# A change to a kernel

A Trainium2 kernel in raw Bass. Each change is traced through the code before it is run; then its result is given, and at the end why.

## The inputs

From the reference program:

~~~python
kernel_name = 'mk_adj_preln_d4_adj_r2_66bd62'
~~~

The reference program's inputs, by name, type and shape:

~~~text
x: float32 [8, 1024, 64]
adj: float32 [1024, 1024]
L0_gnn_embedding: float32 [1024, 16]
L0_gnn_weight: float32 [16, 3, 64, 64]
L0_gnn_bias: float32 [16, 64]
L1_gnn_W: float32 [64, 64]
L2_gnn_Wh: float32 [8, 64, 128]
L2_gnn_bh: float32 [8, 128]
L2_gnn_W_out: float32 [1024, 64]
L2_gnn_b_out: float32 [64]
L3_gnn_net_params: float32 [8192]
~~~

## The kernel

This version passes the check below. Parts that the changes do not touch are left out, as marked.

~~~python
from contextlib import ExitStack, contextmanager
import concourse.bass as bass
from concourse import mybir
F32 = mybir.dt.float32
F32R = mybir.dt.float32r
ALU = mybir.AluOpType
ACT = mybir.ActivationFunctionType
AX = mybir.AxisListType
P = 128
NEG_INF = -1e16
EPS = 1e-5
SLOPE = 0.01
def wait_apart(eng, sem, value):
    eng.wait_ge(sem, value)
    eng.nop(nofuse=True)
class Count:
    def __init__(self, sem):
        self.sem, self.value = sem, 0
    def add(self, instruction):
# ... lines 20 to 28 left out
def build_kernel(nc, x, adj, emb, l0_w, l0_b, l1_w, wh, bh, w_out, b_out, l3_w, out):
    B, N, C = x.shape
    D, K, _, O = l0_w.shape
    H, _, HID = wh.shape
    T = N // P
    BC = B * C
    HN = N // 2
    G2 = 2 * C
    assert BC == HN == 512 and G2 == P and HID == P and K == 3
    with ExitStack() as whole:
# ... lines 39 to 53 left out
        w_heads = sb("w_heads", [P, H, HID + 2 + O])
        m_pair = sb("m_pair", [P, H, 2, P], F32R)
# ... lines 56 to 61 left out
        class LayerNorm:
# ... lines 63 to 79 left out
            def vector(self, v, res_ready=None):
                G = T * B // self.CHUNKS
                def centre(k):
# ... lines 83 to 85 left out
                    nc.vector.tensor_reduce(total, self.groups(res, k), AX.X, ALU.add).then_inc(self.total_ok, 1)
# ... lines 87 to 156 left out
        def prepare(high, low):
            with ExitStack() as ctx:
# ... lines 159 to 167 left out
                m_zeroed, loaded, adj_in, zeroed, ident_ok, consts, pe_done, act_done, dve_done = sems(
# ... lines 169 to 175 left out
                def _(sp):
# ... lines 177 to 183 left out
                    for k in range(2):
                        sp.dma_start(w_heads[k * C:(k + 1) * C, :, 0:HID], wh.rearrange("h c d -> c h d")).then_inc(loaded, 16)
                    sp.dma_start(w_heads[:, :, HID + 2:], w_out.rearrange("(h d) o -> d h o", d=P)).then_inc(loaded, 16)
                    sp.dma_start(b_proj[:], b_out.partition_broadcast(P)).then_inc(loaded, 16)
                    sp.wait_ge(zeroed, 4)
# ... lines 189 to 199 left out
                def _(pool):
                    for tile in (ident, fold, bd1, bd3):
                        nc.gpsimd.memset(tile[:], 0.0).then_inc(zeroed, 1)
# ... lines 203 to 205 left out
                    pool.wait_ge(zeroed, 4)
# ... lines 207 to 242 left out
                def _(pe):
# ... lines 244 to 246 left out
                    nc.tensor.transpose(pb[:, 0:H], bh_rows[:], ident[0:H, 0:H]).then_inc(pe_done, 1)
# ... lines 248 to 257 left out
                def _(v):
                    ln.vector(v, lambda k: v.wait_ge(x_in[k], 16 * PER_CHUNK))
                    for k in range(2):
                        ks = slice(k * C, (k + 1) * C)
                        v.wait_ge(act_done, 5 + 3 * k)
                        nc.vector.tensor_tensor(m_pair[ks, :, 1, ks], m_ps[ks].rearrange("p (h m) -> p h m", h=H)[:, :, ks],
                                                m_pair[ks, :, 0, ks].bitcast(F32), ALU.subtract).then_inc(dve_done, 1)
# ... lines 265 to 285 left out
        def graph_product(tag, v_high, v_low, finish, degrees=False, unrolled=False):
            with ExitStack() as ctx:
# ... lines 288 to 294 left out
                staged, turned_ok, high_ok, low_ok, sum_ok, sum_used = sems(
# ... lines 296 to 314 left out
                def _(pe):
                    def turn(t, u):
                        pe.wait_ge(staged, t + 1)
                        for m in range(T):
                            ins = nc.tensor.transpose(turned[2 * u + m // 4][:, (m % 4) * P:(m % 4 + 1) * P],
                                                      rows[:, u, m * P:(m + 1) * P], ident[:])
                            if m % 4 == 3:
                                ins.then_inc(turned_ok, 1)
                    def multiply(t, u, half):
                        pe.wait_ge(low_ok, 2 * t + half + 1)
                        for m in range(4 * half, 4 * half + 4):
                            mt = slice(m * P, (m + 1) * P)
                            vh = v_high[:, m].rearrange("p b c -> p (b c)")
                            vl = v_low[:, m].rearrange("p b c -> p (b c)")
                            nc.tensor.matmul(total[u][:], cols_h[:, u, mt], vh, start=(m == 0), stop=False)
                            nc.tensor.matmul(total[u][:], cols_h[:, u, mt], vl, start=False, stop=False)
                            ins = nc.tensor.matmul(total[u][:], cols_l[:, u, mt], vh, start=False, stop=(m == T - 1))
                        if half:
                            ins.then_inc(sum_ok, 1)
# ... lines 334 to 351 left out
                def _(a):
# ... lines 353 to 356 left out
                    def split_high(t, u):
                        for half in range(2):
                            cs = slice(half * HN, (half + 1) * HN)
                            a.wait_ge(turned_ok, 2 * t + half + 1)
# ... lines 361 to 405 left out
        class Finish:
            sync = None
            credits = ()
            def turn(self, pe, t, u):
                pass
# ... lines 411 to 440 left out
        class Mix(Finish):
# ... lines 442 to 454 left out
            def turn(self, pe, t, u):
                if self.scaled is None:
                    pe.wait_ge(self.sum_used, t + 2)
                else:
                    pe.wait_ge(self.node_ok, t + 1)
                for k in range(4):
                    ks = slice(k * P, (k + 1) * P)
                    ins = nc.tensor.transpose(self.mixed[0][:, ks], self.node[:, u, ks], ident[:])
                ins.then_inc(self.feat_ps, 1)
# ... lines 464 to 475 left out
            def scalar_late(self, a, t, u):
                a.wait_ge(self.feat_ps, t + 1)
                nc.scalar.activation(self.feat[:, u], self.mixed[0][:], ACT.Copy).then_inc(self.feat_ok, 1)
                if self.end == "split":
                    a.wait_ge(self.part, t + 1)
# ... lines 481 to 492 left out
            def vector_late(self, v, t, u):
                if self.end == "split":
                    v.wait_ge(self.last_ok, t + 1)
                    nc.vector.tensor_tensor(row(self.low, t), self.last[:, u], row(self.high, t).bitcast(F32),
                                            ALU.subtract).then_inc(self.part, 1)
# ... lines 498 to 512 left out
        class MixNorm(Mix):
# ... lines 514 to 524 left out
            def centre(self, v, t):
                total, mean = self.stat[:, t, 0], self.stat[:, t, 1]
                v.wait_ge(self.mix_used, t + 2)
                nc.vector.tensor_reduce(total, res[:, t], AX.X, ALU.add).then_inc(self.total_ok, 1)
# ... lines 529 to 533 left out
            def variance(self, v, t):
                v.wait_ge(self.squared, t + 1)
                nc.vector.tensor_reduce(self.stat[:, t, 2], self.square[:, t % 2], AX.X, ALU.add).then_inc(self.var_ok, 1)
# ... lines 537 to 556 left out
            def normalise(self, a, t):
                a.wait_ge(self.centred, t + 1)
                if t >= 2:
                    a.wait_ge(self.var_ok, t - 1)
                nc.scalar.activation(self.square[:, t % 2], act[:, t], ACT.Square).then_inc(self.squared, 1)
# ... lines 562 to 581 left out
        def node_weights(y1, y2):
            with ExitStack() as ctx:
# ... lines 584 to 600 left out
                early, late = ([tile[:, k].rearrange("p (b d o) -> p b d o", b=2, d=D // 4) for tile in prod]
# ... lines 602 to 622 left out
                def _(a):
# ... lines 624 to 630 left out
                    def split_high(t, u, which):
                        src, dst = ((turned_a, feat_h), (turned_b, feat_b))[which]
                        for half in range(2):
                            a.wait_ge(turned_ok, 4 * t + 2 * which + half + 1)
# ... lines 635 to 673 left out
                def _(pe):
                    def turn(node, turned):
                        for b in range(B):
                            ins = nc.tensor.transpose(turned[:, b * P:(b + 1) * P],
                                                      node[:, b].rearrange("p k c -> p (k c)"), ident[:])
                            if b % 4 == 3:
                                ins.then_inc(turned_ok, 1)
# ... lines 681 to 728 left out
                def _(pool):
# ... lines 730 to 735 left out
                    with pool.Fori(0, T // 2) as i:
                        for u in range(2):
                            t = 2 * i + u
                            for pair in range(4):
                                before = 4 * (4 * t + pair)
                                wait_apart(pool, scaled_ok, UNITS * t + 2 * pair + 4)
                                nc.gpsimd.tensor_tensor(tree[:], scaled[:, pair % 2, 0], scaled[:, pair % 2, 1],
                                                        ALU.add).then_inc(tree_steps, 1)
# ... lines 744 to 750 left out
                                nc.gpsimd.tensor_tensor(tree[:, 2], acc[:, pair % 2, 0], acc[:, pair % 2, 1],
                                                        ALU.add).then_inc(tree_steps, 1)
                                wait_apart(pool, tree_steps, before + 4)
                                nc.gpsimd.tensor_tensor(res[:, t, 2 * pair:2 * pair + 2], tree[:, 0], tree[:, 2],
                                                        ALU.add).then_inc(pair_ok, 1)
                                wait_apart(pool, pair_ok, 4 * t + pair + 3)
                @block.vector
                def _(v):
# ... lines 759 to 775 left out
                    nc.vector.tensor_tensor(res[:], res[:], turned_b[:, 0:T * O].rearrange("p (t c) -> p t c", t=T)
                                            .unsqueeze(2).to_broadcast([P, T, B, C]), ALU.add).then_inc(bias_ok, 1)
# ... lines 778 to 789 left out
                    with done.over(v, T // 2, 2 * UNITS * (DV - 1)) as i:
                        for u in range(2):
                            t = 2 * i + u
                            v.wait_ge(emb_ok, t + 1)
                            for pair in range(4):
# ... lines 795 to 797 left out
                                for half in range(2):
                                    unit = 2 * pair + half
                                    v.wait_ge(prod_ok, UNITS * t + unit + 1)
                                    for d in range(DV):
# ... lines 802 to 816 left out
                                        if d < DV - 1:
                                            done.add(ins)
# ... lines 819 to 822 left out
        class Attention:
            def __init__(self, ctx, tag, passes_in_flight, by_rows=False):
# ... lines 825 to 843 left out
                (self.s_ok, self.s_used, self.zero_ok, self.masked_ok, self.exp_ok,
                 self.turned_ok, self.turned_used, self.av_ok, self.av_used, self.rinv_ok, self.misc_ok,
                 self.misc_used, self.start_ok) = sems(ctx, *(f"{n}{tag}" for n in (
                     "s_ok", "s_used", "zero_ok", "masked_ok", "exp_ok", "turned_ok", "turned_used",
                     "av_ok", "av_used", "rinv_ok", "misc_ok", "misc_used", "start_ok")))
            def begin(self, v, *more):
                credits = (self.s_used, self.s_used, self.turned_used, self.turned_used, self.exp_ok, self.av_ok,
                           self.misc_used, *more)
# ... lines 852 to 868 left out
            def scores_by_rows(self, pe, slot, xx, j, g):
                pe.wait_ge(self.s_used, g + 1)
                js = slice(j * P, (j + 1) * P)
                for n, (x, v) in enumerate(((self.xx_h, self.v_h), (self.xx_l, self.v_h), (self.xx_h, self.v_l))):
                    for half in range(2):
                        rows = slice(half * C, (half + 1) * C)
                        ins = nc.tensor.matmul(self.s_ps[j % 2][:, half * HN:(half + 1) * HN], x[rows, xx, js],
                                               v[rows, slot], start=(n == 0), stop=(n == 2))
                ins.then_inc(self.s_ok, 1)
            def turn(self, pe, j, g):
                pe.wait_ge(self.exp_ok, g + 2)
                for k in range(2):
                    pe.wait_ge(self.turned_used, 2 * g + k + 1)
                    for m in range(4):
                        c = (4 * k + m) * P
                        ins = nc.tensor.transpose(self.turned[k][:, m * P:(m + 1) * P],
                                                  self.score[:, j % 4, c:c + P], ident[:])
                    ins.then_inc(self.turned_ok, 1)
            def mix_values(self, pe, slot, half, quarter, n, g_last):
                if quarter == 0:
                    pe.wait_ge(self.turned_used, 2 * g_last + 4)
                    pe.wait_ge(self.av_used, n + 1)
                for m in (2 * quarter, 2 * quarter + 1):
# ... lines 892 to 894 left out
                if quarter == 3:
                    ins.then_inc(self.av_ok, 1)
            def multiply(self, v, j, g):
                v.wait_ge(self.s_ok, g + 1)
                nc.vector.tensor_tensor(self.score[:, j % 4, :], self.s_ps[j % 2][:], adjs[:, j, :], ALU.mult)\
                    .then_inc(self.s_used, 1)
            def find_zeros(self, v, j, g):
                v.wait_ge(self.s_used, g + 3)
                nc.vector.tensor_scalar(self.zero[:, j % 2, :], self.score[:, j % 4, :], 0.0, -NEG_INF,
                                        ALU.is_equal, ALU.mult).then_inc(self.zero_ok, 1)
            def mask(self, v, slot, j, g):
                wait_apart(v, self.zero_ok, g + 1)
                nc.vector.tensor_tensor_reduce(self.score[:, j % 4, :], self.score[:, j % 4, :],
                                               self.zero[:, j % 2, :], 1.0, 3.0e38, ALU.add, ALU.min,
                                               self.low[:, slot, j:j + 1]).then_inc(self.masked_ok, 1)
            def invert(self, v, slot, half, exps):
                v.wait_ge(self.exp_ok, exps + 1)
                hs = slice(4 * half, 4 * half + 4)
                nc.vector.reciprocal(self.rinv[:, slot, hs], self.sums[:, slot, hs]).then_inc(self.rinv_ok, 1)
            def exponents(self, a, slot, j, g):
                a.wait_ge(self.masked_ok, g + 1)
                nc.scalar.activation(self.score[:, j % 4, :], self.score[:, j % 4, :], ACT.Exp, scale=-1.0,
                                     bias=self.low[:, slot, j:j + 1],
                                     accum_out=self.sums[:, slot, j:j + 1]).then_inc(self.exp_ok, 1)
            def keep_turned(self, a, j, g, sums_done):
                for k in range(2):
                    if j % 4 == 0 and k == 0:
                        a.wait_ge(self.av_ok, sums_done + 1)
                    a.wait_ge(self.turned_ok, 2 * g + k + 1)
                    nc.scalar.activation(
                        self.prob_t[:, j // 4, 4 * k:4 * k + 4, (j % 4) * P:(j % 4 + 1) * P],
                        self.turned[k][:].rearrange("p (m n) -> p m n", m=4), ACT.Copy)\
                        .then_inc(self.turned_used, 1)
        def heads(proj):
            with ExitStack() as ctx:
# ... lines 930 to 933 left out
                m_now = sb("m_now", [P, 2, P], F32R, ctx=ctx)
                w_now = sb("w_now", [P, 2, HID + 2 + O], ctx=ctx)
                cat = sb("cat", [P, N], ctx=ctx)
                o_norm = sb("o_norm", [P, 2, HN], ctx=ctx)
                rinv_rows = sb("rinv_rows", [P, 2, HN], ctx=ctx)
                rinv_line = nc.dram_tensor("rinv_line", (2, HN), F32, kind="Internal").ap()
                positive = sb("positive", [P, HN], ctx=ctx)
                part = sb("part", [P, HN], ctx=ctx)
                (batch_ok, values_ok, m_ok, w_ok, xx_high, v_high, cat_ok, proj_ok, zeroed) = sems(
                    ctx, "batch_ok", "values_ok", "m_ok", "w_ok", "xx_high", "v_high", "cat_ok",
                    "proj_ok", "zeroed_h")
                line_ok = sems(ctx, "line_ok0", "line_ok1")
                rows_ok = sems(ctx, "rows_ok0", "rows_ok1")
                block = ctx.enter_context(nc.Block())
# ... lines 948 to 954 stand in the diff
                    with eng.Fori(0, LOOPED) as i:
                        yield i, False
                    yield TURNING, True
                    yield H // 2 - 1, False
                def base(b, i, s, turning):
                    start = 3 + PER_BATCH * b
                    if isinstance(i, int):
                        return start + 2 * USES * i + ((USES + 1) * s if turning else 2 * (i > TURNING) + USES * s)
                    return start + 2 * USES * i + USES * s
                def late(use, turning):
                    return use + 1 if turning and use > V else use
                def halves(k):
                    return slice(k * HN, (k + 1) * HN)
                def turn_x(pe, use, k, count):
                    pe.wait_ge(batch_ok, count)
                    pe.wait_ge(misc_used, use + 1)
                    for m in range(4):
                        ins = nc.tensor.transpose(misc[:, m * P:(m + 1) * P],
                                                  batch_x[:, 4 * k + m].rearrange("p k c -> p (k c)"), ident[:])
                    ins.then_inc(misc_ok, 1)
                def make_v(pe, use, xx, count):
                    pe.wait_ge(m_ok, count)
                    pe.wait_ge(misc_used, use + 1)
                    nc.tensor.matmul(misc[:], m_now[:, 0], keys_h[:, xx], start=True, stop=False)
                    nc.tensor.matmul(misc[:], m_now[:, 1], keys_h[:, xx], start=False, stop=False)
                    nc.tensor.matmul(misc[:], m_now[:, 0], keys_l[:, xx], start=False, stop=True).then_inc(misc_ok, 1)
                def head_out(pe, slot, p, use, half):
                    pe.wait_ge(w_ok, p + 1)
                    pe.wait_ge(att.av_used, 2 * p + half + 1)
                    pe.wait_ge(misc_used, use + 1)
                    nc.tensor.matmul(misc[:], w_now[:, slot, 0:HID], o_norm[:, half], start=True, stop=True)\
                        .then_inc(misc_ok, 1)
                def project(pe, p, use, w):
                    pe.wait_ge(cat_ok, 2 * p + 2)
                    pe.wait_ge(misc_used, use + 1)
                    for k in range(2):
                        ins = nc.tensor.matmul(misc[k * C:(k + 1) * C, :], w, cat[:, halves(k)], start=True,
                                               stop=True, skip_group_check=True)
                    ins.then_inc(misc_ok, 1)
                def spread(sp, slot, half, inverted, used, count):
                    wait_apart(sp, att.rinv_ok, inverted)
                    wait_apart(sp, att.av_used, used)
                    sp.dma_start(rinv_line[half].rearrange("(n j) -> n j", j=4),
                                 att.rinv[:, slot, 4 * half:4 * half + 4]).then_inc(line_ok[half], 16)
                    wait_apart(sp, line_ok[half], 16 * count)
                    sp.dma_start(rinv_rows[:, half], rinv_line[half].partition_broadcast(P)).then_inc(rows_ok[half], 16)
# ... lines 1001 to 1023 stand in the diff
                        for s in range(2):
# ... lines 1025 to 1053 stand in the diff
                            b = 2 * pair + c
                            for i, turning in pairs(pe):
                                head_pair(b, c, i, turning, isinstance(i, int) and i == H // 2 - 1)
                    p, at = PASSES, 3 + PER_BATCH * B
                    for quarter in range(4):
                        att.mix_values(pe, 1, 1, quarter, 2 * p, T * p - 1)
                    for half in range(2):
                        head_out(pe, 1, p, at + half, half)
                    project(pe, p, at + 2, w_now[:, 1, HID + 2:])
                def split_x(a, slot, k):
                    ks = slice(k * C, (k + 1) * C)
                    nc.scalar.activation(att.xx_h[:, slot, halves(k)], misc[:], ACT.Copy)
                    nc.scalar.activation(keys_h[ks, slot], misc[ks], ACT.Copy).then_inc(xx_high, 1)
                def v_part(a, use, slot):
                    a.wait_ge(misc_ok, use + 1)
                    nc.scalar.activation(att.v_h[:, slot], misc[:], ACT.Copy, scale=-1.0).then_inc(v_high, 1)
                def add_bias(a, slot, p, use, half):
                    if half:
                        a.wait_ge(cat_ok, 2 * p + 1)
                    a.wait_ge(misc_ok, use + 1)
                    nc.scalar.activation(cat[:, halves(half)], misc[:], ACT.Identity, bias=w_now[:, slot, HID:HID + 1],
                                         scale=SLOPE)
                    nc.scalar.activation(positive[:], misc[:], ACT.Relu, bias=w_now[:, slot, HID + 1:HID + 2],
                                         scale=1.0 - SLOPE).then_inc(misc_used, 1)
                def keep_part(a, p, use):
                    a.wait_ge(proj_ok, p + 1)
                    a.wait_ge(misc_ok, use + 1)
                    nc.scalar.activation(part[:].rearrange("p (j n) -> p j n", j=4),
                                         misc[:].rearrange("p (n j) -> p j n", j=4), ACT.Copy).then_inc(misc_used, 1)
                @block.scalar
                def _(a):
                    for k in range(2):
                        a.wait_ge(misc_ok, k + 1)
# ... lines 1087 to 1113 stand in the diff
                    keep_part(a, p, at + 2)
                def leaky(pool, use, half):
                    wait_apart(pool, misc_used, use + 2)
                    nc.gpsimd.tensor_tensor(cat[:, halves(half)], cat[:, halves(half)], positive[:], ALU.add)\
                        .then_inc(cat_ok, 1)
                def stage_x(b):
                    nc.gpsimd.tensor_copy(batch_x[:, :, 0], act[:, :, b, :])
                    nc.gpsimd.tensor_copy(batch_x[:, :, 1], act[:, :, b, :]).then_inc(batch_ok, 1)
                @block.gpsimd
                def _(pool):
                    stage_x(0)
                    nc.gpsimd.tensor_copy(m_now[:], m_pair[:, 0]).then_inc(m_ok, 1)
                    att.begin_gpsimd(pool)
                    pool.wait_ge(misc_ok, 2)
                    stage_x(1)
                    pool.wait_ge(misc_ok, 3)
# ... lines 1130 to 1162 stand in the diff
                    for half in range(2):
                        leaky(pool, at + half, half)
                    pool.wait_ge(misc_used, at + 4)
                    pool.wait_ge(proj_ok, p + 1)
                    nc.gpsimd.tensor_tensor(proj[:, B, :], proj[:, B, :], part[:], ALU.add).then_inc(proj_ok, 1)
                def low_x(v, slot, k):
                    ks = slice(k * C, (k + 1) * C)
                    nc.vector.tensor_tensor(att.xx_l[:, slot, halves(k)], misc[:],
                                            att.xx_h[:, slot, halves(k)].bitcast(F32), ALU.subtract)
                    nc.vector.tensor_tensor(keys_l[ks, slot], misc[ks], keys_h[ks, slot].bitcast(F32),
                                            ALU.subtract).then_inc(misc_used, 1)
                def low_v(v, count, slot):
                    v.wait_ge(v_high, count)
                    nc.vector.scalar_tensor_tensor(out=att.v_l[:, slot], in0=misc[:], scalar=-1.0,
                                                   in1=att.v_h[:, slot].bitcast(F32), op0=ALU.mult,
# ... lines 1178 to 1184 stand in the diff
                        .then_inc(att.av_used, 1)
                @block.vector
                def _(v):
                    att.begin(v)
                    for k in range(2):
# ... lines 1190 to 1221 stand in the diff
            with ExitStack() as ctx:
                att = Attention(ctx, "o", 2, by_rows=True)
                g_now = sb("g_now", [P, HN], ctx=ctx)
                o_sb = sb("o_sb", [P, HN], ctx=ctx)
                y = sb("y", [P, 2, 4, C], ctx=ctx)
                slope = sb("slope", [P, 4, C], ctx=ctx)
                above = sb("above", [P, 4, C], ctx=ctx)
                spread = sb("spread", [P, 2, P], F32R, ctx=ctx)
                g_ok, spread_ok, v_high, v_ok, y_steps, y_done, added = sems(
                    ctx, "g_ok", "spread_ok", "v_high_o", "v_ok", "y_steps", "y_done", "added")
                block = ctx.enter_context(nc.Block())
                misc, misc_ok, misc_used = att.misc, att.misc_ok, att.misc_used
# ... lines 1234 to 1247 left out
                def finish(pool, p, use, half):
                    n = 2 * p + half
                    wait_apart(pool, misc_used, use + 2)
                    nc.gpsimd.tensor_tensor(y[:, half], y[:, half], b_proj[:].unsqueeze(1).to_broadcast([P, 4, C]),
                                            ALU.add).then_inc(y_steps, 1)
# ... lines 1253 to 1257 left out
                    nc.gpsimd.tensor_tensor(proj[:, p, 4 * C * half:4 * C * (half + 1)]
                                            .rearrange("p (m c) -> p m c", m=4), slope[:], above[:], ALU.add)\
# ... lines 1260 to 1262 left out
                def _(pool):
                    nc.gpsimd.tensor_copy(g_now[:], proj[:, 1, :]).then_inc(g_ok, 1)
# ... lines 1265 to 1269 left out
                    pool.wait_ge(misc_ok, 5)
                    pool.wait_ge(v_ok, 1)
                    nc.gpsimd.tensor_copy(g_now[:], proj[:, 2, :]).then_inc(g_ok, 1)
                    pool.wait_ge(g_ok, 2)
                    low_keys(pool, 1, 2)
                    with pool.Fori(0, B // 2) as i:
                        for s in range(2):
                            p = 2 * i + s
                            finish(pool, p, base(p) + OUT[0], 0)
                            wait_apart(pool, misc_ok, base(p) + VALUES + 1)
                            wait_apart(pool, v_ok, p + 2)
                            nc.gpsimd.tensor_copy(g_now[:], proj[:, (p + 2) % B + 1, :]).then_inc(g_ok, 1)
# ... lines 1282 to 1286 left out
                def spread_x(pe, use, k, part, slot):
                    pe.wait_ge(misc_used, use + 1)
                    nc.tensor.matmul(misc[:], spread[:, k], part[:, slot], start=True, stop=True).then_inc(misc_ok, 1)
                def turn_values(pe, use, count):
                    pe.wait_ge(g_ok, count)
                    pe.wait_ge(misc_used, use + 1)
                    for m in range(4):
                        ins = nc.tensor.transpose(misc[:, m * P:(m + 1) * P], g_now[:, m * P:(m + 1) * P], ident[:])
                    ins.then_inc(misc_ok, 1)
                def turn_out(pe, p, use, half):
                    pe.wait_ge(misc_used, use + 1)
# ... lines 1298 to 1301 left out
                    ins.then_inc(misc_ok, 1)
                @block.tensor
                def _(pe):
# ... lines 1305 to 1311 left out
                    pe.wait_ge(misc_used, 5)
                    for j in range(3):
                        att.scores_by_rows(pe, 0, 0, j, j)
                    pe.wait_ge(att.start_ok, 5)
                    with pe.Fori(0, B // 2) as i:
                        for s in range(2):
                            p = 2 * i + s
                            at = base(p)
                            for j in range(T):
                                g = T * p + j
                                if j < 5:
                                    if j == 1:
                                        pe.wait_ge(misc_used, at)
                                    att.scores_by_rows(pe, s, s, j + 3, g + 3)
                                else:
                                    if j == 5:
                                        pe.wait_ge(misc_used, at + LOW[0] + 2)
                                    att.scores_by_rows(pe, 1 - s, 1 - s, j - 5, g + 3)
                                att.turn(pe, j, g)
                                for quarter in (j % 4 - 1, j % 4) if j % 2 else ():
                                    if j < 4:
                                        att.mix_values(pe, 1 - s, 1, quarter, 2 * p, T * p - 1)
                                    else:
                                        if quarter == 0:
                                            pe.wait_ge(misc_used, at + 1)
                                        att.mix_values(pe, s, 0, quarter, 2 * p + 1, T * p + 3)
# ... lines 1338 to 1340 left out
                                elif j in (1, 4):
                                    pe.wait_ge(v_ok, p + 2)
                                    spread_x(pe, at + LOW[j // 4], j // 4, att.v_l, 1 - s)
                                elif j in (2, 6):
                                    turn_out(pe, p, at + OUT[j // 4], j // 4)
                                elif j == 5:
# ... lines 1347 to 1349 left out
                    for quarter in range(4):
                        att.mix_values(pe, 1, 1, quarter, 2 * p, T * p - 1)
                    turn_out(pe, p, at + 1, 1)
                def x_part(a, use, tile, slot, k):
                    a.wait_ge(misc_ok, use + 1)
                    nc.scalar.activation(tile[:, slot, halves(k)], misc[:], ACT.Copy, scale=-1.0).then_inc(misc_used, 1)
# ... lines 1356 to 1358 left out
                def keep_values(a, use, slot):
                    a.wait_ge(misc_ok, use + 1)
                    nc.scalar.activation(att.values[:, slot].rearrange("p (a m) c -> p m a c", a=2),
                                         misc[:].rearrange("p (m a c) -> p m a c", m=4, a=2),
                                         ACT.Copy).then_inc(misc_used, 1)
# ... lines 1364 to 1367 left out
                def _(a):
                    keys_high(a, 0, 1)
                    for k in range(2):
                        ks, other = slice(k * C, (k + 1) * C), slice((1 - k) * C, (2 - k) * C)
                        nc.scalar.activation(spread[ks, k], fold[ks], ACT.Copy).then_inc(spread_ok, 1)
                        nc.scalar.activation(spread[other, k], fold[other], ACT.Copy, scale=0.0).then_inc(spread_ok, 1)
# ... lines 1374 to 1380 left out
                    with a.Fori(0, B // 2) as i:
                        for s in range(2):
                            p = 2 * i + s
                            at = base(p)
                            for j in range(T):
# ... lines 1386 to 1394 left out
                                if j == 1:
                                    a.wait_ge(misc_ok, at)
                                    keep_sum(a, 2 * p - 1)
                                elif j == 5:
                                    a.wait_ge(misc_ok, at + OUT[0] + 1)
# ... lines 1400 to 1403 left out
                    a.wait_ge(misc_ok, at)
                    keep_sum(a, 2 * p - 1)
                    a.wait_ge(misc_ok, at + 1)
                    keep_sum(a, 2 * p)
                @block.vector
                def _(v):
                    att.begin(v)
                    def scale_out(p, use, slot, half):
                        rinv = att.rinv[:, slot, 4 * half:4 * half + 4]
                        v.wait_ge(misc_ok, use + 1)
                        v.wait_ge(att.rinv_ok, 2 * p + 1)
                        v.wait_ge(y_done, 2 * p + half + 1)
                        nc.vector.tensor_tensor(y[:, half], misc[:, 0:4 * C].rearrange("p (m c) -> p m c", m=4),
                                                rinv.unsqueeze(2).to_broadcast([P, 4, C]), ALU.mult)\
                            .then_inc(misc_used, 1)
# ... lines 1419 to 1464 left out
        with ExitStack() as ctx:
            proj = sb("proj", [P, 1 + B, HN], ctx=ctx)
# ... lines 1467 to 1488 left out
~~~

## The check

Each version is built for the chip and then run in the instruction-level simulator with its race detector on. The run must end, and the outputs must be finite and agree with the reference within bounds. A version can fail by a data race, a semaphore race, a deadlock, NaN or inf, wrong values, a read of memory that it has not written, or a refusal by the build. The simulator fills memory that was never written with NaN and refuses most reads of bytes that still belong to an earlier tile.

## Change 1, to the kernel above

~~~diff
--- before.py
+++ after.py
@@ -948,7 +948,7 @@
                 misc, misc_ok, misc_used = att.misc, att.misc_ok, att.misc_used
                 PASSES = B * H
                 USES = 4
-                CAT, V, PROJ = (0, 2), 1, 3
+                V, CAT, PROJ = 0, (1, 2), 3
                 PER_BATCH = 2 + USES * H
                 LOOPED, TURNING = H // 2 - 2, H // 2 - 2
                 def pairs(eng):
@@ -1001,23 +1001,20 @@
                 @block.sync
                 def _(sp):
                     sp.wait_ge(att.start_ok, 5)
-                    sp.wait_ge(zeroed, 2)
                     with sp.Fori(0, PASSES // 2) as i:
                         for s in range(2):
                             p = 2 * i + s
-                            spread(sp, 1 - s, 1, 2 * p + 1, 2 * p + 1, p + 1)
-                            spread(sp, s, 0, 2 * p + 2, 2 * p + 1, p + 1)
-                    p = PASSES
-                    spread(sp, 1, 1, 2 * p + 1, 2 * p + 1, p + 1)
-                    sp.wait_ge(rows_ok[0], 16 * p + 1)
-                    sp.wait_ge(rows_ok[1], 16 * p + 16)
+                            for half in range(2):
+                                spread(sp, s, half, 2 * p + half + 1, 2 * p + half + 1, p + 1)
+                    for half in range(2):
+                        sp.wait_ge(rows_ok[half], 16 * PASSES + 1)
                 @block.tensor
                 def _(pe):
                     for k in range(2):
                         turn_x(pe, k, k, 1)
                     make_v(pe, 2, 0, 1)
                     pe.wait_ge(misc_used, 4)
-                    for j in range(3):
+                    for j in range(4):
                         att.scores_by_rows(pe, 0, 0, j, j)
                     pe.wait_ge(att.start_ok, 5)
                     def head_pair(b, c, i, turning, last):
@@ -1025,29 +1022,37 @@
                             p = H * b + 2 * i + s
                             at = base(b, i, s, turning)
                             xx_next = 1 - c if s and last else c
-                            for j in range(T):
-                                g = T * p + j
-                                if j < 5:
-                                    att.scores_by_rows(pe, s, c, j + 3, g + 3)
-                                else:
-                                    if j == 5:
-                                        pe.wait_ge(misc_used, at + V + 2)
-                                    att.scores_by_rows(pe, 1 - s, xx_next, j - 5, g + 3)
-                                att.turn(pe, j, g)
-                                for quarter in (j % 4 - 1, j % 4) if j % 2 else ():
-                                    if j < 4:
+                            for q in range(4):
+                                j = 2 * q
+                                att.turn(pe, j, T * p + j)
+                                for t in (j + 4, j + 5):
+                                    if q < 2:
+                                        att.scores_by_rows(pe, s, c, t, T * p + t)
+                                    else:
+                                        if t == T:
+                                            pe.wait_ge(misc_used, at + V + 2)
+                                        att.scores_by_rows(pe, 1 - s, xx_next, t - T, T * p + t)
+                                if q == 0:
+                                    make_v(pe, at + V, xx_next, p + 2)
+                                elif turning and q == 1:
+                                    turn_x(pe, at + V + 1, s, b + 2)
+                                elif turning and q == 2:
+                                    head_out(pe, 1 - s, p, at + late(CAT[0], turning), 0)
+                                elif not turning and q == 3:
+                                    project(pe, p, at + PROJ, w_now[:, 1 - s, HID + 2:])
+                                elif not turning:
+                                    head_out(pe, 1 - s, p, at + CAT[q - 1], q - 1)
+                                att.turn(pe, j + 1, T * p + j + 1)
+                                for quarter in (j % 4, j % 4 + 1):
+                                    if q < 2:
                                         att.mix_values(pe, 1 - s, 1, quarter, 2 * p, T * p - 1)
                                     else:
                                         if quarter == 0:
                                             pe.wait_ge(values_ok, p + 1)
                                         att.mix_values(pe, s, 0, quarter, 2 * p + 1, T * p + 3)
-                                if j in (0, 5):
-                                    head_out(pe, 1 - s, p, at + late(CAT[j // 5], turning), j // 5)
-                                elif j == 2:
-                                    make_v(pe, at + V, xx_next, p + 2)
-                                elif j == 3 and turning:
-                                    turn_x(pe, at + V + 1, s, b + 2)
-                                if j == 7:
+                                if turning and q == 2:
+                                    head_out(pe, 1 - s, p, at + late(CAT[1], turning), 1)
+                                elif turning and q == 3:
                                     project(pe, p, at + late(PROJ, turning), w_now[:, 1 - s, HID + 2:])
                     with pe.Fori(0, B // 2) as pair:
                         for c in range(2):
@@ -1087,27 +1092,38 @@
                         split_x(a, 0, k)
                     v_part(a, 2, 0)
                     a.wait_ge(att.start_ok, 5)
-                    att.exponents(a, 0, 0, 0)
+                    for j in range(2):
+                        att.exponents(a, 0, j, j)
                     with a.Fori(0, B) as b:
                         for i, turning in pairs(a):
                             for s in range(2):
                                 p = H * b + 2 * i + s
                                 at = base(b, i, s, turning)
-                                for j in range(T):
+                                for q in range(4):
+                                    j = 2 * q
                                     g = T * p + j
-                                    if j == 3:
+                                    att.keep_turned(a, j, g, 2 * p + j // 4)
+                                    att.exponents(a, s if q < 3 else 1 - s, (j + 2) % T, g + 2)
+                                    if q == 0:
                                         v_part(a, at + V, 1 - s)
-                                    if j == 4 and turning:
+                                    elif turning and q == 1:
                                         wait_apart(a, misc_ok, at + V + 2)
                                         split_x(a, (b + 1) % 2, s)
-                                    if j in (1, 7):
-                                        add_bias(a, 1 - s, p, at + late(CAT[j // 7], turning), j // 7)
-                                    if j == 2:
+                                    elif turning and q == 2:
+                                        add_bias(a, 1 - s, p, at + late(CAT[0], turning), 0)
+                                    elif not turning and q == 3:
+                                        keep_part(a, p, at + PROJ)
+                                    elif not turning:
+                                        add_bias(a, 1 - s, p, at + CAT[q - 1], q - 1)
+                                    att.keep_turned(a, j + 1, g + 1, 2 * p + j // 4)
+                                    att.exponents(a, s if q < 3 else 1 - s, (j + 3) % T, g + 3)
+                                    if q == 1:
                                         nc.scalar.activation(att.values[:, s], act[:, :, b, :], ACT.Copy)\
                                             .then_inc(values_ok, 1)
-                                    att.exponents(a, s if j < T - 1 else 1 - s, (j + 1) % T, g + 1)
-                                    att.keep_turned(a, j, g, 2 * p + j // 4)
-                                keep_part(a, p, at + late(PROJ, turning))
+                                    if turning and q == 2:
+                                        add_bias(a, 1 - s, p, at + late(CAT[1], turning), 1)
+                                    elif turning and q == 3:
+                                        keep_part(a, p, at + late(PROJ, turning))
                     p, at = PASSES, 3 + PER_BATCH * B
                     for half in range(2):
                         add_bias(a, 1, p, at + half, half)
@@ -1130,33 +1146,27 @@
                     nc.gpsimd.tensor_copy(m_now[:], m_pair[:, 1]).then_inc(m_ok, 1)
                     nc.gpsimd.memset(part[:], 0.0)
                     nc.gpsimd.memset(proj[:], 0.0).then_inc(zeroed, 1)
-                    nc.gpsimd.memset(rinv_rows[:, 1], 1.0).then_inc(zeroed, 1)
-                    nc.gpsimd.memset(rinv_rows[:, 0], 1.0).then_inc(rows_ok[0], 1)
+                    for half in range(2):
+                        nc.gpsimd.memset(rinv_rows[:, half], 1.0).then_inc(rows_ok[half], 1)
                     nc.gpsimd.tensor_copy(w_now[:, 1], w_heads[:, H - 1, :]).then_inc(w_ok, 1)
-                    pool.wait_ge(zeroed, 2)
+                    pool.wait_ge(zeroed, 1)
                     with pool.Fori(0, B) as b:
                         for i, turning in pairs(pool):
                             for s in range(2):
                                 p = H * b + 2 * i + s
                                 at = base(b, i, s, turning)
-                                for j in range(2, T + 2):
-                                    if j == 2:
-                                        wait_apart(pool, misc_used, at + 1)
-                                        nc.gpsimd.tensor_copy(w_now[:, s], w_heads[:, (2 * i + s) % H, :])\
-                                            .then_inc(w_ok, 1)
-                                    if j == 3:
-                                        slot = (H * b + 2 * i + s + H - 2) // H
-                                        nc.gpsimd.tensor_tensor(proj[:, slot, :], proj[:, slot, :], part[:], ALU.add)\
-                                            .then_inc(proj_ok, 1)
-                                    if j in (4, 9):
-                                        leaky(pool, at + late(CAT[j // 8], turning), j // 8)
-                                    if j == 7:
-                                        wait_apart(pool, misc_ok, at + V + 1)
-                                        nc.gpsimd.tensor_copy(m_now[:], m_pair[:, (2 * i + s + 2) % H])\
-                                            .then_inc(m_ok, 1)
-                                    if j == 8 and turning and s:
-                                        wait_apart(pool, misc_ok, at + V + 2)
-                                        stage_x((b + 2) % B)
+                                wait_apart(pool, misc_used, at + 1)
+                                nc.gpsimd.tensor_copy(w_now[:, s], w_heads[:, (2 * i + s) % H, :]).then_inc(w_ok, 1)
+                                slot = (H * b + 2 * i + s + H - 2) // H
+                                nc.gpsimd.tensor_tensor(proj[:, slot, :], proj[:, slot, :], part[:], ALU.add)\
+                                    .then_inc(proj_ok, 1)
+                                wait_apart(pool, misc_ok, at + V + 1)
+                                nc.gpsimd.tensor_copy(m_now[:], m_pair[:, (2 * i + s + 2) % H]).then_inc(m_ok, 1)
+                                leaky(pool, at + late(CAT[0], turning), 0)
+                                if turning and s:
+                                    wait_apart(pool, misc_ok, at + V + 2)
+                                    stage_x((b + 2) % B)
+                                leaky(pool, at + late(CAT[1], turning), 1)
                     p, at = PASSES, 3 + PER_BATCH * B
                     pool.wait_ge(misc_used, at + 1)
                     nc.gpsimd.tensor_tensor(proj[:, B, :], proj[:, B, :], part[:], ALU.add).then_inc(proj_ok, 1)
@@ -1178,7 +1188,7 @@
                                                    op1=ALU.subtract).then_inc(misc_used, 1)
                 def normalise(v, p, half):
                     v.wait_ge(att.av_ok, 2 * p + half + 1)
-                    v.wait_ge(rows_ok[half], 16 * p + (16 if half else 1))
+                    v.wait_ge(rows_ok[half], 16 * p + 1)
                     nc.vector.tensor_tensor(o_norm[:, half].rearrange("p (n j) -> p n j", j=4),
                                             att.o_ps[:].rearrange("p (j n) -> p n j", j=4),
                                             rinv_rows[:, half].rearrange("p (n j) -> p n j", j=4), ALU.mult)\
@@ -1190,32 +1200,32 @@
                         v.wait_ge(xx_high, k + 1)
                         low_x(v, 0, k)
                     low_v(v, 1, 0)
-                    for j in range(2):
+                    for j in range(4):
                         att.multiply(v, j, j)
+                        if j:
+                            att.mask(v, 0, j - 1, j - 1)
                         att.find_zeros(v, j, j)
-                    att.mask(v, 0, 0, 0)
                     with v.Fori(0, B) as b:
                         for i, turning in pairs(v):
                             for s in range(2):
                                 p = H * b + 2 * i + s
-                                for j in range(2, T + 2):
+                                for j in range(4, T + 4):
                                     g = T * p + j
+                                    if j in (4, 8):
+                                        normalise(v, p, j // 8)
+                                    if j % 2:
+                                        v.wait_ge(att.turned_ok, 2 * (g - 4) + 2)
+                                    att.multiply(v, j % T, g)
+                                    att.mask(v, s if j <= T else 1 - s, (j - 1) % T, g - 1)
+                                    att.find_zeros(v, j % T, g)
+                                    if j == 5:
+                                        low_v(v, p + 2, 1 - s)
                                     if j == 7 and turning:
                                         v.wait_ge(xx_high, 2 * b + s + 3)
                                         low_x(v, (b + 1) % 2, s)
-                                    if j in (3, 7):
-                                        normalise(v, p, j // 7)
-                                    if j == 6:
-                                        low_v(v, p + 2, 1 - s)
-                                    att.multiply(v, j % T, g)
-                                    att.mask(v, s if j <= T else 1 - s, (j - 1) % T, g - 1)
-                                    att.find_zeros(v, j % T, g)
-                                    if j == 2:
-                                        att.invert(v, 1 - s, 1, T * p)
-                                    if j == 5:
-                                        att.invert(v, s, 0, T * p + 4)
+                                    if j in (7, 11):
+                                        att.invert(v, s, j // 8, T * p + 4 * (j // 8) + 4)
                     p = PASSES
-                    att.invert(v, 1, 1, T * p)
                     for half in range(2):
                         normalise(v, p, half)
         def output_attention(proj):
~~~

### Trace

1. The hunks in order, without judgement.
- Constants: `V, CAT, PROJ = 0, (1, 2), 3`; the use numbers of the `misc` bank change.
- Sync: `spread` now serves `(s, 0)` and `(s, 1)` of its own pass; `rinv_line`, `rinv_rows`, `rows_ok`; the `zeroed` wait and the tail spread go.
- Tensor: four scores ahead instead of three, passes walked in four pairs; `s_ps`, `turned`, `o_ps`, `misc`.
- Scalar: exponents two ahead; `score`, `prob_t`, `values`, `cat`, `part`.
- GpSimd: straight-line order; both `rinv_rows` halves credit `rows_ok`; `zeroed` now waits for 1.
- `normalise`: `rows_ok` threshold is `16 * p + 1` for both halves.
- Vector: multiplies four ahead, a new `turned_ok` wait, moved `normalise`, `low_v`, `invert`.

2. Use numbers of `misc`. A plain pass on tensor issues `make_v` at (q0), `head_out` at+1 (q1), at+2 (q2), `project` at+3 (q3). The last `elif not turning` is reached only for q = 1, 2, so `CAT[q - 1]` stays in range. A turning pass issues at, `turn_x` at+1, then `late` gives 2, 3, 4: `head_out` in mid q2 and at the end of q2, `project` at the end of q3. That is five uses, as `(USES + 1) * s` needs. Scalar and vector consume in that order. First pass: at = 3, `make_v` waits `misc_used` 4, which is one credit plus two `low_x` and one `low_v`. The counts agree.

3. Score slots. `score[:, j % 4]` for g was the tile of g-4, still read by `turn(g-4)`. Even j has no new wait; does multiply overwrite it too early? Tensor issues `att.turn(pe, j, ...)` and then scores j+4 and j+5. For even g, `s_ok >= g+1` comes from a matmul issued after `turn(g-4)`, and the Trainium skill's TensorE page says matmuls start and complete in program order. For odd g, scores j+5 precede `turn(j+1)`, and there `v.wait_ge(att.turned_ok, 2 * (g - 4) + 2)` stands; for g = 5 it is 4, both incs of turns 0 and 1. Closed for both parities.

4. Score banks and prologue. Scores g wait `s_used >= g+1`, with two credits, so multiply g-2 is done and bank g%2 is free. Prologue g = 0..3 needs multiplies 0 and 1, which vector issues. Loop scores run t = 4..11, multiplies g = 8p+4..8p+11, masks 8p+3..8p+10, exponents 8p+2..8p+9; the prologues supply 0..3, 0..3, 0..2, 0..1. No index is skipped or doubled. Mask slot: j <= 8 means index <= 7, slot s; correct. `find_zeros(g)` rewrites `zero[g % 2]` after its wait for `s_used` g+3, that is for multiply g, which vector issues after mask g-2.

5. `normalise` and `o_ps`. `av_ok` starts with one credit. For p = 0, `normalise(0, 0)` waits 1 and makes `av_used` 1; the half-1 mix waits 1 and makes `av_ok` 2; `normalise(0, 1)` at j = 8 waits 2; the half-0 mix at q2 waits `av_used` 2 and gives `av_ok` 3, which pass 1 wants. `o_norm[:, 0]` is rewritten after `av_ok` 2p+1, whose matmul follows the earlier `head_out` on tensor; half 1 likewise follows through 2p+2.

6. The reciprocals. `invert(v, s, 0, 8p+4)` at j = 7 waits `exp_ok` 8p+5: one credit and exponents through 8p+3, columns 0..3. At j = 11 it waits 8p+9, columns 4..7. `rinv_ok` becomes 2p+1 and 2p+2, as `spread` asks. `av_used` 2p+half+1 proves that `normalise(p, half)` has read the old `rinv_rows`. `normalise(p+1, half)` then waits `16(p+1)+1`: the memset's 1 plus every DMA's 16.

7. Can a partial DMA count meet a `rows_ok` wait? At p = 0 the wait of 1 could be met by a DMA, but the first spread needs `av_used`, raised after that wait. Later, only one DMA per half is in flight, and the full 16 plus the credit is demanded, as the skill's DMA page requires. The removed `zeroed` wait in sync is replaced by memset, `rows_ok`, `normalise`, `av_used`. `rinv_line[half]` is rewritten only after the next `normalise` has seen the rows DMA complete. `rinv` of slot s is rewritten two passes later, after `normalise(p+1, half)`. Final waits: 1 + 16·PASSES, exactly the totals.

8. Deadlock, first pass. Tensor: turn 0 needs exponent 0; scores 4, 5 need multiplies 2, 3; `make_v` runs. Scalar: keep 0, exponent 2 (mask 2, prologue), `v_part`. Tensor turn 1 needs exponent 1 and keep 0. Vector j = 4: mask 3 frees exponent 3. Vector j = 5: turn 1, multiply 5, mask 4, `low_v` after `v_high` 2. Tensor q1: scores 7 need multiply 5; `head_out` needs `misc_used` at+2 from `low_v`; turn 3 needs exponent 3. Scalar q1: exponent 4 (mask 4), `add_bias`, keep 3, exponent 5 (mask 5, j = 6), `values`. Everything asked lies earlier.

9. Deadlock, q2 and q3. The half-1 mix ends in q1, so `normalise(p, 1)` at j = 8 can run. Scores 9 need multiply 7, issued at j = 7 before `low_x` and `invert`. `head_out` half 1 needs `av_used` 2p+2 and the first `add_bias`; `add_bias` half 1 needs `cat_ok` 2p+1 from GpSimd's first `leaky`, which waits only on the preceding add. `project` needs the second `leaky`; `keep_part` needs `proj_ok` p+1, issued at the start of the pass on GpSimd. Exponent 8 needs mask 8 at j = 9, which needs turn 5 from q2; exponent 9 needs mask 9 at j = 10. Vector j = 11 needs turn 7, which needs exponent 7 and keep 6. No cycle.

10. Turning pass. `turn_x` at+1 waits `low_v`; `split_x` at scalar q1; `low_x` at j = 7 waits `xx_high` 2b+s+3, 3 for b = s = 0 after the two prologue increments. `head_out` at+2 follows `low_x`. GpSimd's `stage_x` waits `misc_ok` at+2, when `turn_x` has completed. The next batch's scores wait a later `misc_used`, so new `xx` parts are ready.

11. GpSimd buffers. `w_now[:, s]` is rewritten after `misc_used` at+1, when all uses of pass p-1, `project` and `add_bias` included, are consumed. `part` of pass p-1 is complete by the same wait. `m_now` is rewritten after `misc_ok` at+1, after `make_v`. `positive` and `cat` half 1 are guarded by `cat_ok`; half 0 by a `head_out` issued after the last `project`.

12. Slots and the tail. `v_h[:, 1 - s]` was last read by scores 4..7 of pass p-1, ahead of `make_v` on tensor. `values[:, s]` was last read by the mix ending in q1 of pass p-1. `prob_t` halves are guarded by `av_ok` 2p+1 and 2p+2 in `keep_turned`. Tail with p = PASSES: at+0, at+1, at+2 do not use `CAT`; the last half's `invert` has already run at j = 11. Extra scores at the end are simply unused. `begin` is partly left out; initial contents and the credits rest on it, and the same initial tiles were consumed before.

13. No fault remains. The riskiest new access is multiply writing `score[:, j % 4]` four ahead. Even g is closed by tensor order through `s_ok`, odd g by the new `turned_ok` wait. The forecast is that the version passes.

Verdict before the run: it passes the check (chance of passing: 87 in 100).

### Result

The version passed the check. It also gave the right result on a Trainium2 chip.

## Why change 1 passed

A near version deadlocked:

~~~text
DeadlockException: Deadlock detected!
simulate(): machine quiescent with 14 timeline(s) still parked — deadlock:
  Core 0: PE waits for ACT, ACT waits for PE.
  The program has branches, so an instruction said to be still to come may never run.
  Core 0: PE is stuck at I-4087 (Matmult, kernel.py:972): misc_usedh (Sem192) is 20 and must be >= 21. ACT I-7003 (Activation, kernel.py:1077) adds 1 on each pass of its loop, and ACT is stuck in that loop at I-7298; 28 more instructions would add to it.
[cut]
~~~

From that version to this one (the hunks that bear on the fault; one other is left out):

~~~diff
--- before.py
+++ after.py
@@ -1035,8 +1035,12 @@
                                 if q == 0:
                                     make_v(pe, at + V, xx_next, p + 2)
-                                elif q == 3:
-                                    project(pe, p, at + late(PROJ, turning), w_now[:, 1 - s, HID + 2:])
-                                elif q == 2 or not turning:
-                                    head_out(pe, 1 - s, p, at + late(CAT[q - 1], turning), q - 1)
+                                elif turning and q == 1:
+                                    turn_x(pe, at + V + 1, s, b + 2)
+                                elif turning and q == 2:
+                                    head_out(pe, 1 - s, p, at + late(CAT[0], turning), 0)
+                                elif not turning and q == 3:
+                                    project(pe, p, at + PROJ, w_now[:, 1 - s, HID + 2:])
+                                elif not turning:
+                                    head_out(pe, 1 - s, p, at + CAT[q - 1], q - 1)
                                 att.turn(pe, j + 1, T * p + j + 1)
                                 for quarter in (j % 4, j % 4 + 1):
@@ -1047,8 +1051,8 @@
                                             pe.wait_ge(values_ok, p + 1)
                                         att.mix_values(pe, s, 0, quarter, 2 * p + 1, T * p + 3)
-                                if turning and q == 0:
-                                    turn_x(pe, at + V + 1, s, b + 2)
-                                elif turning and q == 1:
-                                    head_out(pe, 1 - s, p, at + late(CAT[0], turning), 0)
+                                if turning and q == 2:
+                                    head_out(pe, 1 - s, p, at + late(CAT[1], turning), 1)
+                                elif turning and q == 3:
+                                    project(pe, p, at + late(PROJ, turning), w_now[:, 1 - s, HID + 2:])
                     with pe.Fori(0, B // 2) as pair:
                         for c in range(2):
@@ -1099,15 +1103,17 @@
                                     j = 2 * q
                                     g = T * p + j
-                                    if q == 1 and turning:
-                                        wait_apart(a, misc_ok, at + V + 2)
-                                        split_x(a, (b + 1) % 2, s)
                                     att.keep_turned(a, j, g, 2 * p + j // 4)
                                     att.exponents(a, s if q < 3 else 1 - s, (j + 2) % T, g + 2)
                                     if q == 0:
                                         v_part(a, at + V, 1 - s)
-                                    elif q == 3:
-                                        keep_part(a, p, at + late(PROJ, turning))
-                                    elif q == 2 or not turning:
-                                        add_bias(a, 1 - s, p, at + late(CAT[q - 1], turning), q - 1)
+                                    elif turning and q == 1:
+                                        wait_apart(a, misc_ok, at + V + 2)
+                                        split_x(a, (b + 1) % 2, s)
+                                    elif turning and q == 2:
+                                        add_bias(a, 1 - s, p, at + late(CAT[0], turning), 0)
+                                    elif not turning and q == 3:
+                                        keep_part(a, p, at + PROJ)
+                                    elif not turning:
+                                        add_bias(a, 1 - s, p, at + CAT[q - 1], q - 1)
                                     att.keep_turned(a, j + 1, g + 1, 2 * p + j // 4)
                                     att.exponents(a, s if q < 3 else 1 - s, (j + 3) % T, g + 3)
@@ -1211,9 +1219,9 @@
                                     att.mask(v, s if j <= T else 1 - s, (j - 1) % T, g - 1)
                                     att.find_zeros(v, j % T, g)
-                                    if j == 6:
+                                    if j == 5:
                                         low_v(v, p + 2, 1 - s)
-                                        if turning:
-                                            v.wait_ge(xx_high, 2 * b + s + 3)
-                                            low_x(v, (b + 1) % 2, s)
+                                    if j == 7 and turning:
+                                        v.wait_ge(xx_high, 2 * b + s + 3)
+                                        low_x(v, (b + 1) % 2, s)
                                     if j in (7, 11):
                                         att.invert(v, s, j // 8, T * p + 4 * (j // 8) + 4)
~~~

The rule comes from the code: engines run their streams in order, and tensor must not wait on vector work that needs scores tensor issues later. `turn_x` is where this could break most easily. It is use at+1 of `misc`, so it waits for `misc_used` at+2, meaning that `low_v` has consumed `make_v`.

The near version issued `turn_x` at the end of q0 under `if turning and q == 0:` and ran `low_v` under `if j == 6:`, after `att.multiply` of tile 6. Tile 6's scores are issued only in q1, behind `turn_x`: a cycle between tensor and vector. The message agrees: a wait for `misc_used` 21 means use 20, so at = 19. By `base` that is b = 0, i = 2, s = 0, the first turning pass, with H = 8. The value 20 is one credit plus uses 0 to 18, so use 19, `make_v`, lacks its `low_v`.

The message names scalar as an adder, but that 21st increment is vector's; vector's part is likely in the cut. Scalar is likely parked at `wait_apart(a, misc_ok, at + V + 2)`.

Here `elif turning and q == 1:` puts `turn_x` behind scores 6 and 7, and `if j == 5:` runs `low_v` once multiply 5 has its scores and turn 1, both issued in q0. Either move alone appears to cut this cycle; not run.

The trace in hindsight. The forecast was right. Steps 8 and 10 decided it: `low_v` at vector j = 5, and "`turn_x` at+1 waits `low_v`". They never set down that scores 6 and 7 precede `turn_x`, which is the order the near version lacked; step 13 instead ranked the score-slot overwrite as riskiest. The credits in steps 2, 4, 5 and 6 rest partly on `begin`, whose body is mostly left out; the message's 20 fits one credit on `misc_used`. The passing check settles the slot reuse, the `rows_ok` counts and the deadlock doubts for the simulator; the correct chip result is a separate run.

To carry over. When work sharing one PSUM bank is moved within a software-pipelined pass, check for each wait on `misc_used` that the consumer of the previous use needs no score tile issued later on the waiting engine, and repeat it for the turning pass.
